# A change to a kernel

A Trainium2 kernel in raw Bass. Each change is traced through the code before it is run; then its result is given, and at the end why.

## The inputs

From the reference program:

~~~python
kernel_name = 'mk_adaln_d1_jaxref_r4_bd0e4c'
~~~

The reference program's inputs, by name, type and shape:

~~~text
L0_attn_hidden_states: float32 [4, 1024, 256]
L0_attn_Wq: float32 [256, 256]
L0_attn_Wk: float32 [256, 256]
L0_attn_Wv: float32 [256, 256]
L0_attn_Wg: float32 [256, 256]
L0_attn_Wo: float32 [256, 256]
L0_attn_lepe_w: float32 [256, 1, 5]
L0_attn_lepe_b: float32 [256]
L0_ffn_router_weight: float32 [32, 256]
L0_ffn_e_score_bias: float32 [32]
L0_ffn_gate_up_proj: float32 [32, 256, 256]
L0_ffn_down_proj: float32 [32, 256, 128]
L0_ffn_shared_gate_w: float32 [256, 256]
L0_ffn_shared_up_w: float32 [256, 256]
L0_ffn_shared_down_w: float32 [256, 256]
L0_c: float32 [4, 256]
L0_wmod: float32 [256, 1536]
~~~

## The kernel

This version passes the check below. Parts that the changes do not touch are left out, as marked.

~~~python
from contextlib import ExitStack
import numpy as np
import concourse.bass as bass
from concourse import mybir
F32 = mybir.dt.float32
I32 = mybir.dt.int32
U32 = mybir.dt.uint32
ALU = mybir.AluOpType
ACT = mybir.ActivationFunctionType
AX_X = mybir.AxisListType.X
PE, DVE, ACTE = mybir.EngineType.PE, mybir.EngineType.DVE, mybir.EngineType.Activation
P = 128
B, S, D = 4, 1024, 256
H, DK = 8, 32
HW = DK // 2
C = D // P
HC = H // C
VW = P + 2
TILES = S // P
HALF = 512
HALVES = S // HALF
TPH = HALF // P
PAIRS = TILES // 2
T = B * S
NT = T // P
TAPS = 5
PAD = TAPS // 2
E, I, TOPK = 32, 128, 6
WCOLS = C * 2 * I + D
# ... lines 30 to 36 left out
ROW = D + 2 * E
REGION = T + P
BLOCKS = T * TOPK // P + E
OUT_ROWS = TOPK * T
BUF = 8
SHIFTS = [1, 2, 4, 8, 16]
# ... lines 43 to 56 stand in the diff
    with ctx:
        def sb(name, shape, dt=F32):
            return ctx.enter_context(nc.sbuf_tensor(name, shape, dt))
        def psum(name, shape):
            return ctx.enter_context(nc.psum_tensor(name, shape, F32))
        def sem(name):
            return ctx.enter_context(nc.semaphore(name))
        rows = nc.dram_tensor("expert_rows", ((E + 1) * REGION, ROW), F32, kind="Internal").ap()
        h2_cols = nc.dram_tensor("h2_cols", (PARTS - 2, P, C, HALF), F32, kind="Internal").ap()
        outs = nc.dram_tensor("expert_outs", (OUT_ROWS, D), F32, kind="Internal").ap()
        ps_narrow = psum("ps_narrow", [P, 2, 512])
        ps_wide = psum("ps_wide", [P, 2, 2, 512])
        ps_kv = psum("ps_kv", [P, C, 512])
# ... lines 70 to 72 left out
        ident = cst[:, 0:P]
# ... lines 74 to 77 left out
        rcst = sb("rcst", [P, 2 * P + E + TILES + BLOCKS + 1])
        before = rcst[:, 0:P]
# ... lines 80 to 95 stand in the diff
            n = int(np.prod(shape))
            o = at[0] if overlay is None else overlay
            if overlay is None:
                at[0] += n
            assert o + n <= ARENA, (o, n)
            v = arena[0:rows_, o:o + n]
            if len(shape) == 2:
                v = v.rearrange("p (a b) -> p a b", a=shape[0])
            if len(shape) == 3:
                v = v.rearrange("p (a b c) -> p a b c", a=shape[0], b=shape[1])
            return v
        wall = take(E, WCOLS)
        wall_end = at[0]
        at[0] = 0
        fin = [[take(PART, D) for _ in range(TOPK)] for _ in range(FIN)]
        assert at[0] <= wall_end
        at[0] = 0
# ... lines 113 to 120 left out
        EARLY = at[0] // WCOLS
# ... lines 122 to 146 left out
        h1_at = at[0]
        h1t = take(C, S)
        rden_x = take(TILES, P, overlay=h1_at, rows_=TILES * H)
        at[0] = max(at[0], wall_end)
        wr = take(C, E)
        h2t_at = at[0]
        h2t = take(C, S)
        yb = take(BUF, D, overlay=h2t_at)
        h2_at = at[0]
# ... lines 156 to 164 stand in the diff
        gate_tmp = take(2, D, overlay=hrow_at)
        routing_at = at[0]
        ebias = take(E)
        neg_mean = [take(TILES) for _ in range(2)]
# ... lines 169 to 173 left out
        logit_at = at[0]
        logit = take(TILES, E)
# ... lines 176 to 191 stand in the diff
        hmid = take(2, P)
        at[0] = max(at[0], routing_end)
# ... lines 194 to 213 stand in the diff
        s_h2p = [sem(f"s_h2_part_in{i}") for i in range(PARTS)]
        s_out = sem("s_out_written")
# ... lines 216 to 218 left out
        s_link = sem("s_dve_link")
# ... lines 220 to 225 left out
        s_qkp, s_vp, s_gp = sem("s_qk_projected"), sem("s_vt_projected"), sem("s_g_projected")
# ... lines 227 to 233 left out
        s_rdb = sem("s_rden_broadcast")
# ... lines 235 to 238 left out
        s_x2 = sem("s_x2_added")
# ... lines 240 to 243 left out
        s_tap, s_hrow = sem("s_first_tap"), sem("s_rows_copied")
        s_mask, s_rank, s_taken, s_slot = sem("s_chosen"), sem("s_ranked"), sem("s_ranks_taken"), sem("s_slots")
        s_sg, s_sgs = sem("s_shared_gate"), sem("s_shared_silu")
        s_su, s_sm = sem("s_shared_up"), sem("s_shared_mid")
        s_sd, s_sx = sem("s_shared_down"), sem("s_shared_added")
        s_cnt, s_nb, s_end, s_cmp, s_find = (sem("s_counted"), sem("s_blocks_of"), sem("s_ends"), sem("s_compared"),
                                             sem("s_found"))
        s_table = sem("s_table")
        s_xb = [sem(f"s_block_in{i}") for i in range(BUF)]
# ... lines 253 to 255 left out
        s_y, s_yc = sem("s_down"), sem("s_down_weighted")
        s_dest = sem("s_dest")
        s_put = [sem(f"s_outputs_put{i}") for i in range(BUF)]
# ... lines 259 to 266 stand in the diff
        GATES = 2 * D
        MOD_LOADS = [(ct, c_t), (wmod[:, :, 0:GATES], w_mod[:, :, 0:GATES])]
        PROJ_LOADS = [(cst[:], consts), (wq, w_q), (wk, w_k), (rdim, rope_dim), (wv, w_v), (wg, w_g),
                      (wmod[:, :, GATES:], w_mod[:, :, GATES:])]
        LOADS = [(rcst[:], rank_consts), (wo, w_o), (lw, lepe_w), (lb, lepe_b), (wr, w_router), (ebias, e_bias)]
        SHARED_LOADS = [(wsg, w_sg), (wsu, w_su), (wsd, w_sd)]
# ... lines 273 to 279 stand in the diff
        def expert_of(engine, j):
            return nc.values_load(table[0:1, 0, bass.ds(j, 1)], engines=(engine,), min_val=0, max_val=E - 1,
                                  skip_runtime_bounds_check_because="the table's experts are kept under E when it is made")
        @block.sync
        def _(sp):
            sp.dma_start(x2[:, 0:TILES, :], x_v[0]).then_inc(s_x_first, 16)
            for dst, src in MOD_LOADS:
                sp.dma_start(dst, src).then_inc(s_w_mod, 16)
            for dst, src in PROJ_LOADS:
                sp.dma_start(dst, src).then_inc(s_w_proj, 16)
            for dst, src in LOADS:
                sp.dma_start(dst, src).then_inc(s_w, 16)
            for b in range(1, B):
                sp.dma_start(x2[:, b * TILES:(b + 1) * TILES, :], x_v[b]).then_inc(s_x_rest, 16)
            sp.wait_ge(s_pad_row, 1)
            sp.dma_start(rows[E * REGION:E * REGION + P, :], pad_row[:]).then_inc(s_stored, 16)
            def keep_h2(b):
                sp.wait_ge(s_h2t, (b + 1) * PAIRS)
                for hf in range(HALVES):
                    sp.dma_start(h2_cols[b * HALVES + hf], h2t[:, :, hf * HALF:(hf + 1) * HALF]).then_inc(s_stored, 16)
            for dst, src in SHARED_LOADS:
                sp.dma_start(dst, src).then_inc(s_shared_in, 16)
            def load_h2(i):
                sp.dma_start(shared_in[i], h2_cols[ORDER[i]]).then_inc(s_h2p[i], 16)
# ... lines 304 to 334 stand in the diff
                    at_row = sp.value_load(table[0:1, 1, bass.ds(j, 1)], min_val=0, max_val=E * REGION)
# ... lines 336 to 345 stand in the diff
            sp.wait_ge(s_y, BLOCKS)
            for n in range(PARTS):
                if n >= FIN:
                    sp.wait_ge(s_res, n - FIN + 1)
                first = ORDER[n] * PART * P
# ... lines 351 to 375 stand in the diff
                pool.wait_ge(s_yc, j + 1)
# ... lines 377 to 382 stand in the diff
            act.wait_ge(s_w_mod, WAIT_MOD)
            nc.scalar.activation(sc, ct, ACT.Silu).then_inc(s_cond, 1)
            def alone(n):
                nc.scalar.copy(spare_a[:, n:n + 1], spare_a[:, 3:4])
            def norm_sums(norm, b, dump):
                for t in range(TILES):
                    if norm == 1 and t % TPH == 0:
                        act.wait_ge(s_x2, b * HALVES + t // TPH + 1)
# ... lines 391 to 398 left out
                for t in range(TILES):
                    last = nc.scalar.activation(dump[:, t:t + 1, :], x2[:, bass.ds(b * TILES + t, 1), :], ACT.Square,
                                                bias=neg_mean[norm][:, t:t + 1], accum_out=squares[norm][:, t:t + 1])
                last.then_inc(s_squares[norm], 1)
            def shared_silu(i):
# ... lines 404 to 411 stand in the diff
            def body(b, front, back, follows):
                def copy_h1(b, p):
# ... lines 414 to 419 left out
                def copy_kv(p):
                    act.wait_ge(s_kvt, b * PAIRS + p + 1)
                    nc.scalar.copy(k_sb[:, 2 * p:2 * p + 2, :], ps_wide[:, p % 2, 0].rearrange("p (t d) -> p t d", d=D))
                    nc.scalar.copy(v_sb[:, 2 * p:2 * p + 2, :, 0:P],
                                   ps_wide[:, p % 2, 1].rearrange("p (t c n) -> p t c n", c=C, n=P)).then_inc(s_kvc, 1)
                def copy_vt(hf, slot):
                    act.wait_ge(s_vp, b * HALVES + hf + 1)
# ... lines 427 to 430 left out
                def copy_g(hf, slot):
                    act.wait_ge(s_gp, b * HALVES + hf + 1)
                    nc.scalar.copy(gt[:, :, hf * HALF:(hf + 1) * HALF], ps_wide[:, slot]).then_inc(s_g, 1)
# ... lines 434 to 437 left out
                if back:
                    act.wait_ge(s_hrow, b)
# ... lines 440 to 442 left out
                if front:
                    copy_vt(0, 0)
# ... lines 445 to 451 stand in the diff
                    copy_vt(1, 0)
                    act.wait_ge(s_vt, b * HALVES + HALVES)
                    for c in range(C):
                        last = nc.scalar.activation(lepe[:, c], vt[:, c, 0:S], ACT.Identity, bias=lb[:, c:c + 1],
# ... lines 456 to 458 left out
                if back:
                    act.wait_ge(s_stored, 16 + (b - 1) * (16 * HALVES))
                    for p in range(PAIRS):
                        act.wait_ge(s_tr2, (b - 1) * PAIRS + p + 1)
# ... lines 463 to 470 stand in the diff
                if front:
                    for p in range(PAIRS - 1):
# ... lines 473 to 482 left out
                if front:
                    act.wait_ge(s_vsum, b + 1)
                    for hf in range(HALVES):
                        act.wait_ge(s_num, b * HALVES + hf + 1)
# ... lines 487 to 499 left out
            def copy_block(j, u, early):
# ... lines 501 to 503 left out
                nc.scalar.copy(xbt[:, u % 2, :], ps_narrow[:, u % 2, 0:C * P]).then_inc(s_xbc, 1)
            def silu(j, u, early):
# ... lines 506 to 508 left out
                nc.scalar.activation(hsil[:, u % 2, :], ps_wide[:, 0, u % 2, 0:P], ACT.Silu).then_inc(s_hs, 1)
            def copy_weights(j, u, early):
# ... lines 511 to 513 left out
                nc.scalar.copy(wgu[:, u % 4:u % 4 + 1, :], wall[:, bass.ds(e, 1), 0:DOWN]).then_inc(s_wgu, 1)
            def steps(g, first, last):
                for u in range(UNROLL):
                    j = g * UNROLL + u
                    if not (last and u == UNROLL - 1):
                        copy_block(j + 1, u + 1, first and u == 0)
                    if not (last and u >= UNROLL - 3):
                        copy_weights(j + 3, u + 3, first and u == 0)
                    silu(j, u, first and u < 2)
# ... lines 523 to 541 stand in the diff
        @block.tensor
        def _(pe):
            mm = nc.tensor.matmul
# ... lines 545 to 568 left out
            def shared_gate(i):
                if i not in (2, 3):
                    pe.wait_ge(s_h2p[i], 16)
                if i:
                    pe.wait_ge(s_sgs, i)
                else:
                    pe.wait_ge(s_shared_in, 16 * len(SHARED_LOADS))
                    pe.wait_ge(s_x2, B * HALVES - 1)
                shared(wsg, i, 0, s_sg)
            def shared_up(i):
                if i:
                    pe.wait_ge(s_sm, i)
                else:
                    pe.wait_ge(s_x2, B * HALVES)
                shared(wsu, i, 1, s_su)
            def shared_down(i):
                pe.wait_ge(s_sm, i + 1)
                if i:
                    pe.wait_ge(s_sx, i)
                for t in range(PART):
                    for c in range(C):
# ... lines 590 to 595 stand in the diff
                    for i in range(2):
                        for c in range(C):
                            last = nc.tensor.transpose(ps_narrow[:, p % 2, c * 2 * P + i * P:c * 2 * P + (i + 1) * P],
                                                       src[:, 2 * p + i, c * P:(c + 1) * P], ident)
# ... lines 600 to 622 left out
                def rank():
                    pe.wait_ge(s_mask, b)
                    mm(ps_narrow[:, 1, 0:TILES * E], before, mask, start=True, stop=False)
                    mm(ps_narrow[:, 1, 0:TILES * E], ones, seen[:, 0:TILES, :], start=False, stop=True).then_inc(s_rank, 1)
                first = isinstance(b, int) and b == 0
                hurry = front and back and not follows
                if front:
# ... lines 630 to 636 left out
                    if later:
                        pe.wait_ge(s_x2, b * HALVES - 1)
                    project(wq, h1t, 0, 0, s_qkp)
                    if later:
                        pe.wait_ge(s_x2, b * HALVES)
# ... lines 642 to 651 left out
                    pe.wait_ge(s_vt, b * HALVES + 1)
                    project(wq, h1t, 1, 0, s_qkp)
                    pe.wait_ge(s_g, b * HALVES + 1)
# ... lines 655 to 663 left out
                if not front:
                    shared_gate(0)
                    shared_up(0)
                    shared_gate(1)
                if back:
# ... lines 669 to 674 stand in the diff
                        elif front:
                            pe.wait_ge(s_h1, b * PAIRS + 3 + p)
                        turn(h2, s_h2, s_tr2, (b - 1) * PAIRS, p)
# ... lines 678 to 686 left out
                if front:
                    pe.wait_ge(s_qk, b * 4 + 4)
                    for p in range(PAIRS):
                        if p == 0:
                            pe.wait_ge(s_vt, b * HALVES + 2)
                        elif p == 1:
                            pe.wait_ge(s_g, b * HALVES + 2)
# ... lines 694 to 696 left out
                if front:
                    if first:
                        pe.wait_ge(s_mod_row, B)
# ... lines 700 to 716 left out
                if front:
# ... lines 718 to 722 left out
                    def broadcast(hf):
                        for m in range(C):
                            last = mm(ps_wide[:, hf, m], head_rows[:, m * P:(m + 1) * P],
                                      rden_x[:, hf * TPH:(hf + 1) * TPH, :], start=True, stop=True)
                        last.then_inc(s_rdb, 1)
                    numerators(0)
# ... lines 729 to 734 stand in the diff
                    shared_gate(2)
                    shared_down(1)
                    shared_up(2)
                if front:
                    pe.wait_ge(s_rdx, b + 1)
# ... lines 740 to 745 stand in the diff
                    if p >= 2:
# ... lines 747 to 751 left out
                if front:
# ... lines 753 to 758 stand in the diff
                if front:
# ... lines 760 to 780 stand in the diff
                if not early:
# ... lines 782 to 796 left out
            def down(j, e, u, early):
                pe.wait_ge(s_hm, j + 1)
                if not early:
                    pe.wait_ge(s_yc, j - 1)
                mm(ps_wide[:, 1, u % 2, 0:D], hmid[:, u % 2, :], wall[:, bass.ds(e, 1), DOWN:DOWN + D],
                   start=True, stop=True).then_inc(s_y, 1)
            def steps(g, first, last):
                for u in range(UNROLL):
                    j = g * UNROLL + u
                    if not (last and u == UNROLL - 1):
                        turn_block(j + 1, g * LAPS + (u + 1) // BUF, (u + 1) % BUF, first and u == 0)
                    gate_up(j, u, first and u < 2)
                    if not (first and u < 1):
                        down(j - 1, expert_of(PE, j - 1), (u - 1) % 2, first and u < 3)
# ... lines 811 to 844 stand in the diff
                dve.wait_ge(s_squares[norm], b + 1)
                link(v.tensor_scalar(rs_v, squares[norm], 1.0 / D, EPS, ALU.mult, ALU.add))
                link(v.tensor_scalar(rs_y.bitcast(I32), rs_v.bitcast(I32), -0.5, RSQRT_SEED, ALU.mult, ALU.add))
# ... lines 848 to 851 left out
            def first_norm(b):
# ... lines 853 to 857 left out
                v.tensor_copy(mod_bcol[:, :, None], mod_col[:, :, bass.ds(b, 1)]).then_inc(s_bcol, 1)
            v.memset(spare_a[:], 0.0).then_inc(s_spare, 1)
# ... lines 860 to 863 left out
            v.memset(score[:, :, E:E + 2], SENTINEL).then_inc(s_slot, 1)
# ... lines 865 to 867 left out
            v.memset(v_sb[:, :, :, P:VW], 1.0).then_inc(s_hrow, 1)
            inverse_roots(0, 0)
            dve.wait_ge(s_cond, 1)
            v.tensor_copy(sc_b, sc.rearrange("p c b -> p (c b)")[:, :, None].to_broadcast([P, C * B, P])).then_inc(s_cond_spread, 1)
# ... lines 872 to 877 left out
            v.tensor_scalar(pad_row[:, D + E:ROW], pad_no.to_broadcast([P, E]), float(OUT_ROWS - T), None,
                            ALU.add).then_inc(s_pad_row, 1)
            v.tensor_scalar(tok, tok0, -float(T), None, ALU.add)
            dve.wait_ge(s_w_proj, WAIT_PROJ)
            def mod_rows(b):
# ... lines 883 to 892 left out
                v.tensor_scalar(mod_row[:, b, 2, :], ps_kv[:, 1, 0:D], 1.0, None, ALU.add).then_inc(s_mod_row, 1)
            def gate_of(n):
                return mod_row[:, n * PART // TILES, 3:4, :].to_broadcast([P, PART, D])
            def shared_mid(i):
                dve.wait_ge(s_sgs, i + 1)
                dve.wait_ge(s_su, i + 1)
                v.tensor_tensor(mid[i], mid[i], ps_wide[:, 1], ALU.mult).then_inc(s_sm, 1)
            def shared_add(i):
                dve.wait_ge(s_sd, i + 1)
# ... lines 902 to 904 left out
                v.tensor_tensor(part, part, by_tile, ALU.add).then_inc(s_sx, 1)
            def body(b, front, back, follows):
                a = b - 1
                def rotate(hf, slot, n):
# ... lines 909 to 916 left out
                    v.tensor_tensor(turned, ps_wide[:, slot], rdim[:, 1:2, cols].to_broadcast([P, C, HALF]),
                                    ALU.mult).then_inc(s_qkread, 1)
                    dve.wait_ge(s_qkread, b * 4 + n)
                    if not is_q:
                        v.tensor_tensor(kt[:, 0, cols], straight[:, 0], turned[:, 1], ALU.subtract)
                        v.tensor_tensor(kt[:, 1, cols], straight[:, 1], turned[:, 0], ALU.add).then_inc(s_qk, 1)
# ... lines 923 to 928 left out
                def add_o(hf):
                    dve.wait_ge(s_wo, b * HALVES + hf + 1)
                    part = x2[:, bass.ds(b * TILES + hf * TPH, TPH), :]
                    v.tensor_tensor(part, part, ps_wide[:, hf].rearrange("p a (t d) -> p (a t) d", d=D), ALU.add).then_inc(s_x2, 1)
                def softmax():
# ... lines 934 to 936 left out
                    v.tensor_tensor(logit, lg, mx[:, :, None].to_broadcast(wide), ALU.subtract).then_inc(s_lgm, 1)
# ... lines 938 to 958 left out
                def take_ranks():
                    dve.wait_ge(s_rank, b)
                    v.tensor_tensor(comb, ps_narrow[:, 1, 0:TILES * E].rearrange("p (t e) -> p t e", e=E),
                                    base1[:, None, :].to_broadcast(wide), ALU.add).then_inc(s_taken, 1)
# ... lines 963 to 969 stand in the diff
                    link(last)
                    v.tensor_scalar(slot_i[:, :, 0:TOPK], slot8[:, :, 0:TOPK], -1.0, None, ALU.add)
                    link(v.tensor_tensor(comb, prob, mask, ALU.mult))
# ... lines 973 to 981 left out
                    v.tensor_scalar(tok, tok, float(S), None, ALU.add).then_inc(s_slot, 1)
# ... lines 983 to 1023 left out
                if front:
                    v.tensor_tensor(wo_g, wo, mod_row[:, bass.ds(b, 1), 0, :].to_broadcast([P, C, D]), ALU.mult).then_inc(s_wg, 1)
                    dve.wait_ge(s_tap, b + 1)
                    v.tensor_tensor(vsum, vsum_h[:, :, 0], vsum_h[:, :, 1], ALU.add).then_inc(s_vsum, 1)
                    convolve(range(1, 2) if first else range(1, TAPS))
                hurry = front and back and not follows
# ... lines 1030 to 1052 left out
                if front:
# ... lines 1054 to 1059 left out
                    dve.wait_ge(s_rdt, b + 1)
                    v.tensor_tensor(rden_x, ps_narrow[0:TILES * H, 0:1, 0:P].to_broadcast([TILES * H, TILES, P]),
# ... lines 1062 to 1067 stand in the diff
                    take_ranks()
                if not front:
                    shared_mid(1)
                    slots()
                if front:
                    for hf in range(HALVES):
                        cols = slice(hf * HALF, (hf + 1) * HALF)
                        dve.wait_ge(s_numc, b * HALVES + hf + 1)
                        dve.wait_ge(s_rdb, b * HALVES + hf + 1)
                        v.tensor_tensor(num[:, hf], num[:, hf], ps_wide[:, hf], ALU.mult).then_inc(s_rdread, 1)
                        dve.wait_ge(s_rdread, b * HALVES + hf + 1)
                        if hf == 0:
                            dve.wait_ge(s_conv, b + 1)
                        link(v.tensor_tensor(num[:, hf], num[:, hf], lepe[:, :, cols], ALU.add))
# ... lines 1082 to 1120 stand in the diff
                    dve.wait_ge(s_y, j - 1)
                v.tensor_tensor(hmid[:, u % 2, :], hsil[:, u % 2, :], ps_wide[:, 0, u % 2, P:2 * P], ALU.mult).then_inc(s_hm, 1)
            def weigh(j, e, n, u):
                if not (isinstance(n, int) and n == 0):
                    dve.wait_ge(s_put[u % BUF], n * 16)
                v.tensor_copy(dest[:, u % BUF:u % BUF + 1], xb[:, u % BUF, bass.ds(e + D + E, 1)]).then_inc(s_dest, 1)
                dve.wait_ge(s_y, j + 1)
                v.tensor_scalar(yb[:, u % BUF, :], ps_wide[:, 1, u % 2, 0:D], xb[:, u % BUF, bass.ds(e + D, 1)], None,
                                ALU.mult).then_inc(s_yc, 1)
            def steps(g, first, last):
                expert = {}
                if not first:
                    expert[-1] = expert_of(DVE, g * UNROLL - 1)
                for u in range(UNROLL):
                    j = g * UNROLL + u
                    expert[u] = expert_of(DVE, j)
                    middle(j, u, first and u < 2)
                    if not (first and u < 1):
                        weigh(j - 1, expert[u - 1], g * LAPS + (u - 1) // BUF, (u - 1) % UNROLL)
                return expert
            G = BLOCKS // UNROLL
            shared_add(1)
            for i in range(2, BEFORE):
# ... lines 1144 to 1150 stand in the diff
            def finish(n):
                dve.wait_ge(s_fin[n], 16 * len(BY_DVE))
                f = fin[n % FIN]
                part = x2[:, ORDER[n] * PART:(ORDER[n] + 1) * PART, :]
# ... lines 1155 to 1161 stand in the diff
            for n in range(PARTS):
                i = BEFORE + n
                if BEFORE < i <= PARTS:
# ... lines 1165 to 1221 left out
~~~

## The check

Each version is built for the chip and then run in the instruction-level simulator with its race detector on. The run must end, and the outputs must be finite and agree with the reference within bounds. A version can fail by a data race, a semaphore race, a deadlock, NaN or inf, wrong values, a read of memory that it has not written, or a refusal by the build. The simulator fills memory that was never written with NaN and refuses most reads of bytes that still belong to an earlier tile.

## Change 1, to the kernel above

~~~diff
--- before.py
+++ after.py
@@ -43,14 +43,16 @@
 LEAD = SHIFTS[-1]
 ROUNDS = BLOCKS // BUF
 FIN = 4
+AHEAD = 6
 BY_DVE, BY_PE = [0, 1, 2], [3, 4, 5]
 LAPS = 2
 UNROLL = LAPS * BUF
 PART = TPH
 PARTS = NT // PART
 ORDER = [0, 1, PARTS - 2, PARTS - 1] + list(range(2, PARTS - 2))
-BEFORE = 7
-LINKS = 63
+BEFORE = 4
+FULL = (T - S) * TOPK // P - E
+assert FULL == BLOCKS // 2 and FULL % UNROLL == 0
 def adaln_block_kernel(nc, x, w_q, w_k, w_v, w_g, w_o, lepe_w, lepe_b, w_router, e_bias, w_experts,
                        w_sg, w_su, w_sd, c_t, w_mod, rope_dim, consts, rank_consts, out):
     ctx = ExitStack()
@@ -80,16 +82,17 @@
         ones = rcst[:, P:2 * P]
         base1 = rcst[:, 2 * P:2 * P + E]
         tok0 = rcst[:, 2 * P + E:2 * P + E + TILES]
-        block_no = rcst[0:E, 2 * P + E + TILES:2 * P + E + TILES + BLOCKS]
+        block_no = rcst[0:E, 2 * P + E + TILES:2 * P + E + TILES + FULL]
+        ended = rcst[0:E, 2 * P + E + TILES + FULL:2 * P + E + TILES + 2 * FULL]
         pad_no = rcst[:, 2 * P + E + TILES + BLOCKS:2 * P + E + TILES + BLOCKS + 1]
         pad_row = sb("pad_row", [P, ROW])
         seen = sb("seen", [P, TILES + 1, E])
-        ecol = sb("ecol", [E, 4])
-        ecol_i = sb("ecol_i", [E, 2], I32)
+        ecol = sb("ecol", [E, 8])
+        ecol_i = sb("ecol_i", [E, 4], I32)
         table = sb("table", [1, 2, BLOCKS], I32)
         pad_f = sb("pad_f", [1, E])
         pad_at = sb("pad_at", [1, E], I32)
-        ARENA = 38620
+        ARENA = 38608
         arena = sb("arena", [P, ARENA])
         at = [0]
         def take(*shape, overlay=None, rows_=P):
@@ -156,9 +159,7 @@
         h2 = take(TILES, D)
         wgu = take(4, DOWN, overlay=h2_at)
         hrow_at = at[0]
-        hrow = take(TILES, ROW)
-        xb = take(BUF, ROW, overlay=hrow_at)
-        assert BUF <= TILES
+        hrow_odd = take(TILES, ROW)
         wmod = take(C, MOD, overlay=h2t_at)
         sc_b = take(C * B, P, overlay=h2t_at + C * MOD)
         assert C * MOD + C * B * P <= C * S + TILES * D
@@ -176,16 +177,18 @@
         prob = take(TILES, E)
         psm = take(TILES)
         score = take(TILES, E + 2)
+        left_at = at[0]
         left = take(TILES, E + 2)
         top8 = take(TILES, 8)
         comb = take(TILES, E)
+        counted_at = at[0]
         counted = [take(TILES, LEAD + E) for _ in range(3)]
         mask = counted[0][:, :, LEAD:]
         slot8 = take(TILES, 8)
         tok = take(TILES)
-        tab_f = take(3, BLOCKS, overlay=logit_at, rows_=1)
-        after_blk = take(BLOCKS, overlay=logit_at + 3 * BLOCKS, rows_=E)
-        assert logit_at + 4 * BLOCKS <= at[0]
+        tab_of = [take(3, FULL, overlay=left_at, rows_=1), take(3, FULL, overlay=counted_at, rows_=1)]
+        started = take(FULL, overlay=counted_at + 3 * FULL, rows_=E)
+        assert left_at + 3 * FULL <= left_at + TILES * (E + 2) + TILES * 8
         routing_end, at[0] = at[0], routing_at
         xbt = take(2, C * P)
         hsil = take(2, P)
@@ -194,20 +197,27 @@
         wsg = take(C, D)
         wsu = take(C, D)
         wsd = take(C, D)
-        from_dram = [take(C, HALF) for _ in range(2)]
-        shared_in = from_dram + [h2t[:, :, hf * HALF:(hf + 1) * HALF] for hf in range(HALVES)] + from_dram * 2
-        own = take(C, HALF)
-        at_rows = [take(C, HALF, overlay=h2_at + i * C * HALF) for i in range(2)]
-        LATE = -(-C * HALF // WCOLS)
-        mid = [own, take(C, HALF, overlay=(E - LATE) * WCOLS)] + (at_rows + [own]) * 2
-        slot_i = sb("slot_i", [P, TILES, 8], U32)
-        spare_v, spare_a, spare_p = sb("spare_v", [P, 1]), sb("spare_a", [P, 4]), sb("spare_p", [P, 2])
-        s_held, s_spare = sem("s_gpsimd_held"), sem("s_spare_zeroed")
+        ring_at = at[0]
+        xb = take(BUF, ROW)
+        hrow_even = take(TILES, ROW, overlay=ring_at)
+        assert BUF == TILES
+        at[0] = max(at[0], ring_at + 3 * C * HALF)
+        hrows = [hrow_even, hrow_odd]
+        LATE_AT = h1_at - C * HALF
+        LATE = E - LATE_AT // WCOLS
+        late = [take(C, HALF, overlay=LATE_AT + i * C * HALF) for i in range(3)]
+        after_rows = [take(C, HALF, overlay=hrow_at + i * C * HALF) for i in range(2)]
+        shared_in = ([late[2], late[1]] + [h2t[:, :, hf * HALF:(hf + 1) * HALF] for hf in range(HALVES)] + after_rows * 2)
+        mid = ([late[0], late[2]] + [take(C, HALF, overlay=h2_at + i * C * HALF) for i in range(2)]
+               + [take(C, HALF, overlay=ring_at + i * C * HALF) for i in range(3)] + [take(C, HALF, overlay=h2t_at)])
+        slots_i = [sb(f"slot_i{n}", [P, TILES, TOPK], U32) for n in range(2)]
+        spare_v, spare_a = sb("spare_v", [P, 1]), sb("spare_a", [P, 4])
+        s_spare = sem("s_spare_zeroed")
         dest = sb("dest", [P, BUF], U32)
         s_w_mod, s_w_proj, s_w = sem("s_modulation_in"), sem("s_projections_in"), sem("s_weights_in")
         s_x_first, s_x_rest = sem("s_x_first_in"), sem("s_x_rest_in")
         s_stored = sem("s_padding_block_and_h2_stored")
-        s_scat = sem("s_rows_scattered")
+        s_scat = [sem(f"s_rows_scattered{b}") for b in range(B)]
         s_pad = sem("s_padding_written")
         s_wall = sem("s_experts_in")
         s_shared_in = sem("s_shared_weights_in")
@@ -259,8 +269,6 @@
         s_fin = [sem(f"s_outputs_in{i}") for i in range(PARTS)]
         s_fin_pe = [sem(f"s_outputs_in_for_tensor{i}") for i in range(PARTS)]
         s_acc, s_res = sem("s_planes_summed"), sem("s_result")
-        def summed(n):
-            return ps_wide[:, 0] if n % 2 else ps_narrow
         block = ctx.enter_context(nc.Block())
         x_v = x.rearrange("b (t p) d -> b p t d", p=P)
         out_v = out.rearrange("b (t p) d -> p (b t) d", p=P)
@@ -273,7 +281,7 @@
         WAIT_MOD, WAIT_PROJ, WAIT_W = 16 * len(MOD_LOADS), 16 * len(PROJ_LOADS), 16 * len(LOADS)
         def rounds(engine, body):
             body(0, True, False, True)
-            with engine.Fori(1, B - 1) as b:
+            for b in range(1, B - 1):
                 body(b, True, True, True)
             body(B - 1, True, True, False)
             body(B, False, True, False)
@@ -304,31 +312,23 @@
             for b in range(B - 1):
                 keep_h2(b)
             sp.wait_ge(s_stored, 16 + 16 * (B - 1) * HALVES)
-            for i in (0, 1):
-                load_h2(i)
+            sp.wait_ge(s_gp, B * HALVES)
+            load_h2(0)
             sp.wait_ge(s_kv, B)
             sp.wait_ge(s_conv, B)
-            sp.wait_ge(s_scat, (B - 2) * (16 * TILES * TOPK))
-            for e in range(E - LATE):
-                if e == EARLY:
-                    sp.wait_ge(s_x2, B * HALVES)
+            for e in range(EARLY):
                 sp.dma_start(wall[:, e], w_experts[:, e]).then_inc(s_wall, 16)
-            for i in (4, 5):
-                sp.wait_ge(s_su, i - 3)
-                load_h2(i)
+            sp.wait_ge(s_rdb, B * HALVES)
+            load_h2(1)
+            sp.wait_ge(s_x2, B * HALVES)
+            for e in range(EARLY, E - LATE):
+                sp.dma_start(wall[:, e], w_experts[:, e]).then_inc(s_wall, 16)
             sp.wait_ge(s_sd, 2)
             for e in range(E - LATE, E):
                 sp.dma_start(wall[:, e], w_experts[:, e]).then_inc(s_wall, 16)
-            sp.wait_ge(s_table, 1)
-            for e in range(E):
+            def write_padding(e):
                 first = sp.value_load(pad_at[0:1, e:e + 1], min_val=0, max_val=E * REGION - P)
                 sp.dma_start(rows[bass.ds(first, P), :], pad_row[:]).then_inc(s_pad, 16)
-                if e == E // 2:
-                    sp.wait_ge(s_su, 5)
-                    load_h2(6)
-            sp.wait_ge(s_table, 2)
-            sp.wait_ge(s_pad, 16 * E)
-            sp.wait_ge(s_scat, 16 * NT * TOPK)
             def load_blocks(g, first_round):
                 for u in range(BUF):
                     j = g * BUF + u
@@ -336,10 +336,28 @@
                     if not first_round:
                         sp.wait_ge(s_yc, j - BUF + 1)
                     sp.dma_start(xb[:, u, :], rows[bass.ds(at_row, P), :]).then_inc(s_xb[u], 16)
+            HALFWAY = FULL // BUF
+            PADS = 4
+            first_padded = HALFWAY - 2 - E // PADS
+            sp.wait_ge(s_table, 1)
+            for b in range(B - 1):
+                sp.wait_ge(s_scat[b], 16 * TILES * TOPK)
             load_blocks(0, True)
-            sp.wait_ge(s_su, 6)
-            load_h2(7)
-            with sp.Fori(1, ROUNDS) as g:
+            for g in range(1, HALFWAY):
+                load_blocks(g, False)
+                at_expert = (g - first_padded) * PADS
+                if 0 <= at_expert < E:
+                    if at_expert == 0:
+                        sp.wait_ge(s_table, 2)
+                    for e in range(at_expert, at_expert + PADS):
+                        write_padding(e)
+            sp.wait_ge(s_table, 3)
+            sp.wait_ge(s_pad, 16 * E)
+            sp.wait_ge(s_scat[B - 1], 16 * TILES * TOPK)
+            load_blocks(HALFWAY, False)
+            for i in (BEFORE, BEFORE + 1):
+                load_h2(i)
+            with sp.Fori(HALFWAY + 1, ROUNDS) as g:
                 load_blocks(g, False)
             for u in range(BUF):
                 sp.wait_ge(s_put[u], 16 * ROUNDS)
@@ -351,25 +369,23 @@
                 for k in BY_PE + BY_DVE:
                     sp.dma_start(fin[n % FIN][k], outs[k * T + first:k * T + first + PART * P, :].rearrange(
                         "(t p) d -> p t d", p=P)).then_inc(s_fin_pe[n] if k in BY_PE else s_fin[n], 16)
+                if n in (1, 2):
+                    sp.wait_ge(s_su, BEFORE + n)
+                    load_h2(BEFORE + 1 + n)
         @block.gpsimd
         def _(pool):
-            def hold(n):
-                pool.wait_ge(s_held, n + 1)
-                nc.gpsimd.tensor_tensor(spare_p[:, 0:1], spare_p[:, 1:2], spare_p[:, 1:2], ALU.add).then_inc(s_held, 1)
-            nc.gpsimd.memset(spare_p[:], 0.0).then_inc(s_held, 1)
             last_row = nc.gpsimd.to_reg(E * REGION - 1)
             last_out = nc.gpsimd.to_reg(OUT_ROWS - 1)
-            with pool.Fori(0, B) as b:
+            def scatter_row(b, n):
+                t, k = n // TOPK, n % TOPK
+                nc.gpsimd.indirect_dma_start(rows, bass.IndirectOffsetOnAxis(ap=slots_i[b % 2][:, t, k:k + 1], axis=0),
+                                             hrows[b % 2][:, t, :], None, bounds_check=last_row,
+                                             oob_is_err=True).then_inc(s_scat[b], 16)
+            for b in range(B):
                 pool.wait_ge(s_slot, b + 2)
                 pool.wait_ge(s_hrow, b + 2)
-                hold(2 * b)
-                for t in range(TILES):
-                    for k in range(TOPK):
-                        nc.gpsimd.indirect_dma_start(rows, bass.IndirectOffsetOnAxis(ap=slot_i[:, t, k:k + 1], axis=0),
-                                                     hrow[:, t, :], None, bounds_check=last_row,
-                                                     oob_is_err=True).then_inc(s_scat, 16)
-                pool.wait_ge(s_scat, (b + 1) * (16 * TILES * TOPK))
-                hold(2 * b + 1)
+                for n in range(TILES * TOPK if b < B - 1 else AHEAD):
+                    scatter_row(b, n)
             for j in range(BLOCKS):
                 u = j % BUF
                 pool.wait_ge(s_dest, j + 1)
@@ -377,6 +393,9 @@
                 nc.gpsimd.indirect_dma_start(outs, bass.IndirectOffsetOnAxis(ap=dest[:, u:u + 1], axis=0),
                                              yb[:, u, :], None, bounds_check=last_out,
                                              oob_is_err=False).then_inc(s_put[u], 16)
+                n = AHEAD + j // 2
+                if j % 2 and n < TILES * TOPK:
+                    scatter_row(B - 1, n)
         @block.scalar
         def _(act):
             act.wait_ge(s_spare, 1)
@@ -404,8 +423,6 @@
                 act.wait_ge(s_sg, i + 1)
                 if i == 2:
                     act.wait_ge(s_hrow, B + 1)
-                if i >= 4:
-                    act.wait_ge(s_sd, i - 3 if i > 4 else 1)
                 nc.scalar.activation(mid[i], ps_wide[:, 0], ACT.Silu).then_inc(s_sgs, 1)
             act.wait_ge(s_x_first, 16)
             norm_sums(0, 0, lepe_rows)
@@ -445,7 +462,7 @@
                     copy_g(0, 1)
                 if follows:
                     act.wait_ge(s_x_rest, 16 * (B - 1))
-                    if not isinstance(b, int):
+                    if b:
                         act.wait_ge(s_o, b * HALVES)
                     norm_sums(0, b + 1, lepe_rows)
                 if front:
@@ -463,8 +480,10 @@
                         nc.scalar.copy(h2t[:, :, p * 2 * P:(p + 1) * 2 * P],
                                        ps_narrow[:, p % 2].rearrange("p (c n) -> p c n", c=C)).then_inc(s_h2t, 1)
                 def copy_rows():
-                    act.wait_ge(s_held, 2 * b - 1)
-                    nc.scalar.copy(hrow[:, :, 0:D], h2).then_inc(s_hrow, 1)
+                    a = b - 1
+                    if a >= 2:
+                        act.wait_ge(s_scat[a - 2], 16 * TILES * TOPK)
+                    nc.scalar.copy(hrows[a % 2][:, :, 0:D], h2).then_inc(s_hrow, 1)
                 def exponentials():
                     act.wait_ge(s_lgm, b)
                     nc.scalar.activation(prob, logit, ACT.Exp).then_inc(s_exp, 1)
@@ -523,19 +542,26 @@
             G = BLOCKS // UNROLL
             act.wait_ge(s_wall, 16 * E)
             act.wait_ge(s_sd, BEFORE)
+            act.wait_ge(s_slot, B + 1)
             for j in range(3):
                 copy_weights(j, j, True)
             copy_block(0, 0, True)
             steps(0, True, False)
-            with act.Fori(1, G - 1) as g:
+            for g in range(1, G // 2):
+                steps(g, False, False)
+            with act.Fori(G // 2, G - 1) as g:
                 steps(g, False, False)
             steps(G - 1, False, True)
             def put_out(n):
                 act.wait_ge(s_res, n + 1)
                 tiles = slice(ORDER[n] * PART, (ORDER[n] + 1) * PART)
                 act.dma_start(out_v[:, tiles, :], x2[:, tiles, :]).then_inc(s_out, 16)
+            act.wait_ge(s_yc, BLOCKS)
             for n in range(PARTS):
                 if BEFORE + n < PARTS:
+                    if BEFORE + n == PARTS - 1:
+                        for u in range(BUF):
+                            act.wait_ge(s_put[u], 16 * ROUNDS)
                     shared_silu(BEFORE + n)
                 put_out(n)
             act.wait_ge(s_out, 16 * PARTS)
@@ -590,6 +616,25 @@
                         last = mm(ps_kv[:, t // 2, (t % 2) * D:(t % 2 + 1) * D], mid[i][:, c, t * P:(t + 1) * P],
                                   wsd[:, c, :], start=(c == 0), stop=(c == C - 1))
                 last.then_inc(s_sd, 1)
+            def count(late_half, ps):
+                pe.wait_ge(s_slot, B + late_half)
+                last = mm(ps[0:E, 1, 0:1], seen[:, 0, :], ones[:, 0:1], start=True, stop=True)
+                if late_half:
+                    last = mm(ps[0:1, 1, E:2 * E], ones[:, 0:1], seen[:, 0, :], start=True, stop=True)
+                last.then_inc(s_cnt, 1)
+            def starts(late_half, ps):
+                pe.wait_ge(s_nb, late_half + 1)
+                mm(ps[0:E, 1, 1:2], before[0:E, 0:E], ecol[:, 4 * late_half:4 * late_half + 1], start=True,
+                   stop=True).then_inc(s_end, 1)
+            def find(late_half, ps):
+                pe.wait_ge(s_cmp, late_half + 1)
+                mm(ps[0:1, 1, P:P + FULL], ones[0:E, 0:1], ended, start=True, stop=True)
+                if late_half:
+                    mm(ps[0:1, 1, 2 * P:2 * P + FULL], ecol[:, 3:4], ended, start=True, stop=False)
+                    last = mm(ps[0:1, 1, 2 * P:2 * P + FULL], ecol[:, 6:7], started, start=False, stop=True)
+                else:
+                    last = mm(ps[0:1, 1, 2 * P:2 * P + FULL], ecol[:, 0:1], ended, start=True, stop=True)
+                last.then_inc(s_find, 1)
             def body(b, front, back, follows):
                 def turn(src, ready, done, first, p):
                     pe.wait_ge(ready, first + p + 1)
@@ -669,6 +714,7 @@
                     if not front:
                         pe.wait_ge(s_rdx, b)
                         pe.wait_ge(s_taken, b)
+                        pe.wait_ge(s_table, 1)
                     for p in range(PAIRS):
                         if p >= 2:
                             pe.wait_ge(s_h2t, (b - 1) * PAIRS + p - 1)
@@ -729,6 +775,8 @@
                     pe.wait_ge(s_rden, b + 1)
                     nc.tensor.transpose(ps_narrow[:, 0, 0:P], rden, ident).then_inc(s_rdt, 1)
                     numerators(1)
+                if hurry:
+                    count(0, ps_narrow)
                 if back and not hurry:
                     rank()
                 if not front:
@@ -740,6 +788,8 @@
                     broadcast(0)
                     pe.wait_ge(s_numc, b * HALVES + 1)
                     broadcast(1)
+                if hurry:
+                    starts(0, ps_narrow)
                 def turn_next(p):
                     if p == 1 and back:
                         pe.wait_ge(s_taken, b + 1)
@@ -753,6 +803,8 @@
                     pe.wait_ge(s_wg, b + 1)
                     pe.wait_ge(s_o, b * HALVES + 1)
                     project_out(0)
+                if hurry:
+                    find(0, ps_narrow)
                 if follows:
                     turn_next(2)
                     turn_next(3)
@@ -760,21 +812,12 @@
                     pe.wait_ge(s_o, b * HALVES + 2)
                     project_out(1)
             rounds(pe, body)
-            pe.wait_ge(s_slot, B + 1)
-            mm(ps_narrow[0:E, 0, 0:1], seen[:, TILES, :], ones[:, 0:1], start=True, stop=True)
-            mm(ps_narrow[0:1, 0, E:2 * E], ones[:, 0:1], seen[:, TILES, :], start=True, stop=True).then_inc(s_cnt, 1)
-            pe.wait_ge(s_nb, 1)
-            mm(ps_narrow[0:E, 1, 0:1], before[0:E, 0:E], ecol[:, 1:2], start=True, stop=True).then_inc(s_end, 1)
-            pe.wait_ge(s_cmp, 1)
-            mm(ps_narrow[0:1, 0, 0:BLOCKS], ones[0:E, 0:1], after_blk[:], start=True, stop=True)
-            mm(ps_narrow[0:1, 0, 256:256 + BLOCKS], ecol[:, 1:2], after_blk[:], start=True, stop=True).then_inc(s_find, 1)
             for i in range(2, BEFORE):
                 if i + 1 < BEFORE:
                     shared_gate(i + 1)
                 shared_down(i)
                 if i + 1 < BEFORE:
                     shared_up(i + 1)
-            pe.wait_ge(s_table, 2)
             pe.wait_ge(s_wall, 16 * E)
             def turn_block(j, n, u, early):
                 pe.wait_ge(s_xb[u], (n + 1) * 16)
@@ -811,34 +854,43 @@
             G = BLOCKS // UNROLL
             turn_block(0, 0, 0, True)
             steps(0, True, False)
-            with pe.Fori(1, G - 1) as g:
+            pe.wait_ge(s_sx, BEFORE)
+            count(1, ps_kv)
+            for g in range(1, G // 2):
+                steps(g, False, False)
+                if g == 1:
+                    starts(1, ps_kv)
+                if g == 2:
+                    find(1, ps_kv)
+            with pe.Fori(G // 2, G - 1) as g:
                 steps(g, False, False)
             steps(G - 1, False, True)
             down(BLOCKS - 1, expert_of(PE, BLOCKS - 1), (BLOCKS - 1) % 2, False)
             pe.wait_ge(s_yc, BLOCKS)
-            for i in range(BEFORE, PARTS):
-                shared_gate(i)
-                shared_up(i)
-                shared_down(i)
+            pe.wait_ge(s_table, 3)
             for n in range(PARTS):
+                i = BEFORE + n
+                if i < PARTS:
+                    shared_gate(i)
+                    shared_up(i)
                 pe.wait_ge(s_fin_pe[n], 16 * len(BY_PE))
-                if n >= 2:
-                    pe.wait_ge(s_res, n - 1)
-                elif n:
-                    pe.wait_ge(s_sm, PARTS)
+                if n:
+                    pe.wait_ge(s_res, n)
                 for a in range(2):
                     for k in BY_PE:
-                        last = mm(summed(n)[:, a], ident, fin[n % FIN][k][:, 2 * a:2 * a + 2, :], start=(k == BY_PE[0]),
+                        last = mm(ps_narrow[:, a], ident, fin[n % FIN][k][:, 2 * a:2 * a + 2, :], start=(k == BY_PE[0]),
                                   stop=(k == BY_PE[-1]))
                 last.then_inc(s_acc, 1)
+                if i < PARTS:
+                    shared_down(i)
         @block.vector
         def _(dve):
             v = nc.vector
-            linked = [0, 0]
+            linked = [0]
             def link(ins):
                 ins.then_inc(s_link, 1)
-                linked[1] += 1
-                dve.wait_ge(s_link, linked[0] + linked[1])
+                linked[0] += 1
+                dve.wait_ge(s_link, linked[0])
             def alone():
                 v.memset(spare_v[:], 0.0)
             def inverse_roots(norm, b):
@@ -963,7 +1015,9 @@
                     dve.wait_ge(s_taken, b + 1)
                     link(v.tensor_tensor(comb, comb, mask, ALU.mult))
                 def slots():
-                    dve.wait_ge(s_held, 2 * a + 1)
+                    if a >= 2:
+                        dve.wait_ge(s_scat[a - 2], 16 * TILES * TOPK)
+                    hrow, slot_i = hrows[a % 2], slots_i[a % 2]
                     v.tensor_copy(seen[:, 0, :], seen[:, TILES, :])
                     for t in range(TILES):
                         last = v.max(slot8[:, t, :], comb[:, t, :])
@@ -1062,6 +1116,8 @@
                                     tile_mask[:, :, None].to_broadcast([TILES * H, TILES, P]), ALU.mult).then_inc(s_rdx, 1)
                     if first:
                         convolve(range(3, TAPS))
+                if hurry:
+                    count_blocks(0, ps_narrow)
                 if not front:
                     shared_add(0)
                 if back and not hurry:
@@ -1082,39 +1138,52 @@
                         if hf == 0:
                             dve.wait_ge(s_g, b * HALVES + HALVES)
                         v.tensor_tensor(num[:, hf], num[:, hf], gt[:, :, cols], ALU.mult).then_inc(s_o, 1)
+                        if hurry and hf == 0:
+                            compare_blocks(0, ps_narrow)
                 if front:
                     add_o(0)
+                    if hurry:
+                        make_table(0, ps_narrow)
                     add_o(1)
                 if back and follows:
                     slots()
-            linked[:] = [linked[1], 0]
-            body(0, True, False, True)
-            start = linked[0] + linked[1]
-            with dve.Fori(1, B - 1) as b:
-                linked[:] = [(b - 1) * LINKS + start, 0]
-                body(b, True, True, True)
-                assert linked[1] == LINKS, linked[1]
-            linked[:] = [start + (B - 2) * LINKS, 0]
-            body(B - 1, True, True, False)
-            body(B, False, True, False)
-            dve.wait_ge(s_cnt, 1)
-            ei = ecol_i
-            v.tensor_tensor(pad_f[:], ps_narrow[0:1, 0, E:2 * E], base1[0:1, :], ALU.add)
-            link(v.tensor_scalar(ei[:, 0:1], ps_narrow[0:E, 0, 0:1], float(P - 1), None, ALU.add))
-            link(v.tensor_scalar(ei[:, 1:2], ei[:, 0:1], P.bit_length() - 1, None, ALU.arith_shift_right))
-            v.tensor_copy(ecol[:, 1:2], ei[:, 1:2]).then_inc(s_nb, 1)
-            v.tensor_scalar(pad_at[:], pad_f[:], -1.0, None, ALU.add).then_inc(s_table, 1)
-            dve.wait_ge(s_end, 1)
-            link(v.tensor_tensor(ecol[:, 2:3], ps_narrow[0:E, 1, 0:1], ecol[:, 1:2], ALU.add))
-            v.tensor_scalar(after_blk[:], block_no, ecol[:, 2:3], None, ALU.is_ge).then_inc(s_cmp, 1)
-            dve.wait_ge(s_find, 1)
-            f_e, f_before = ps_narrow[0:1, 0, 0:BLOCKS], ps_narrow[0:1, 0, 256:256 + BLOCKS]
-            v.tensor_scalar(table[:, 0, :], f_e, float(E - 1), None, ALU.min)
-            link(v.scalar_tensor_tensor(tab_f[:, 0, :], f_before, -1.0, block_no[0:1, :], ALU.mult, ALU.add))
-            link(v.tensor_scalar(tab_f[:, 1, :], tab_f[:, 0, :], float(P), None, ALU.mult))
-            link(v.scalar_tensor_tensor(tab_f[:, 2, :], f_e, float(REGION), tab_f[:, 1, :], ALU.mult, ALU.add))
-            v.tensor_scalar(table[:, 1, :], tab_f[:, 2, :], float(E * REGION), None, ALU.min).then_inc(s_table, 1)
-            dve.wait_ge(s_table, 2)
+            def count_blocks(late_half, ps):
+                dve.wait_ge(s_cnt, late_half + 1)
+                ei = ecol_i[:, 2 * late_half:2 * late_half + 2]
+                if late_half:
+                    link(v.tensor_tensor(pad_f[:], ps[0:1, 1, E:2 * E], base1[0:1, :], ALU.add))
+                    v.tensor_scalar(pad_at[:], pad_f[:], -1.0, None, ALU.add).then_inc(s_table, 1)
+                link(v.tensor_scalar(ei[:, 0:1], ps[0:E, 1, 0:1], float(P - 1 if late_half else 0), None, ALU.add))
+                link(v.tensor_scalar(ei[:, 1:2], ei[:, 0:1], P.bit_length() - 1, None, ALU.arith_shift_right))
+                if late_half:
+                    link(v.tensor_copy(ecol[:, 3:4], ei[:, 1:2]))
+                    v.tensor_tensor(ecol[:, 4:5], ecol[:, 3:4], ecol[:, 2:3], ALU.subtract).then_inc(s_nb, 1)
+                else:
+                    v.tensor_copy(ecol[:, 0:1], ei[:, 1:2]).then_inc(s_nb, 1)
+            def compare_blocks(late_half, ps):
+                dve.wait_ge(s_end, late_half + 1)
+                if late_half:
+                    link(v.tensor_copy(ecol[:, 7:8], ps[0:E, 1, 1:2]))
+                    link(v.tensor_tensor(ecol[:, 5:6], ecol[:, 7:8], ecol[:, 4:5], ALU.add))
+                    v.tensor_scalar(started, block_no, ecol[:, 7:8], None, ALU.is_ge)
+                    v.tensor_scalar(ended, block_no, ecol[:, 5:6], None, ALU.is_ge).then_inc(s_cmp, 1)
+                else:
+                    link(v.tensor_tensor(ecol[:, 1:2], ps[0:E, 1, 1:2], ecol[:, 0:1], ALU.add))
+                    v.tensor_scalar(ended, block_no, ecol[:, 1:2], None, ALU.is_ge).then_inc(s_cmp, 1)
+                    link(v.tensor_scalar(ecol[:, 2:3], ps[0:E, 1, 1:2], -1.0, float(FULL), ALU.mult, ALU.add))
+                    link(v.tensor_scalar(ecol[:, 2:3], ecol[:, 2:3], 0.0, None, ALU.max))
+                    link(v.tensor_tensor(ecol[:, 2:3], ecol[:, 2:3], ecol[:, 0:1], ALU.min))
+                    v.tensor_scalar(ecol[:, 6:7], ecol[:, 2:3], -1.0, None, ALU.mult)
+            def make_table(late_half, ps):
+                dve.wait_ge(s_find, late_half + 1)
+                tab_f, to = tab_of[late_half], slice(late_half * FULL, (late_half + 1) * FULL)
+                f_e, f_before = ps[0:1, 1, P:P + FULL], ps[0:1, 1, 2 * P:2 * P + FULL]
+                v.tensor_scalar(table[:, 0, to], f_e, float(E - 1), None, ALU.min)
+                link(v.scalar_tensor_tensor(tab_f[:, 0, :], f_before, -1.0, block_no[0:1, :], ALU.mult, ALU.add))
+                link(v.tensor_scalar(tab_f[:, 1, :], tab_f[:, 0, :], float(P), None, ALU.mult))
+                link(v.scalar_tensor_tensor(tab_f[:, 2, :], f_e, float(REGION), tab_f[:, 1, :], ALU.mult, ALU.add))
+                v.tensor_scalar(table[:, 1, to], tab_f[:, 2, :], float(E * REGION), None, ALU.min).then_inc(s_table, 1)
+            rounds(dve, body)
             def middle(j, u, early):
                 dve.wait_ge(s_hs, j + 1)
                 if not early:
@@ -1144,7 +1213,15 @@
                 shared_mid(i)
                 shared_add(i)
             steps(0, True, False)
-            with dve.Fori(1, G - 1) as g:
+            count_blocks(1, ps_kv)
+            for g in range(1, G // 2):
+                steps(g, False, False)
+                if g == 1:
+                    compare_blocks(1, ps_kv)
+                if g == 2:
+                    make_table(1, ps_kv)
+            dve.wait_ge(s_table, 3)
+            with dve.Fori(G // 2, G - 1) as g:
                 steps(g, False, False)
             expert = steps(G - 1, False, True)
             weigh(BLOCKS - 1, expert[UNROLL - 1], ROUNDS - 1, UNROLL - 1)
@@ -1155,7 +1232,7 @@
                 link(v.tensor_tensor(f[0], f[0], f[1], ALU.add))
                 link(v.tensor_tensor(f[0], f[0], f[2], ALU.add))
                 dve.wait_ge(s_acc, n + 1)
-                link(v.tensor_tensor(f[0], f[0], summed(n)[:].rearrange("p a (t d) -> p (a t) d", d=D), ALU.add))
+                link(v.tensor_tensor(f[0], f[0], ps_narrow[:].rearrange("p a (t d) -> p (a t) d", d=D), ALU.add))
                 link(v.tensor_tensor(f[0], f[0], gate_of(ORDER[n]), ALU.mult))
                 dve.wait_ge(s_sx, n + 1)
                 v.tensor_tensor(part, part, f[0], ALU.add).then_inc(s_res, 1)
~~~

### Trace

1. Hunks in order.
   - Constants: AHEAD=6, BEFORE 7 to 4, LINKS dropped, FULL = 3072*6/128-32 = 112 = 224/2, and 112%16=0.
   - `block_no` is cut to 112 columns. `ended` takes the other 112 of `rcst`. `ecol` has 8 columns and `ecol_i` 4. ARENA is 38608.
   - Arena: `hrow_odd` sits at hrow_at and `hrow_even` shares bytes with `xb`. `tab_of`, `started`, `late`, `after_rows`, `mid`, `shared_in` and `slots_i` are placed anew. `s_scat` becomes one semaphore per batch.
   - `rounds` is unrolled in Python.
   - SP: load order, padding inside the first-half rounds, later `load_h2` calls. Pool: no holds, and batch 3 scatters interleave with output scatters.
   - ACT: waits on `s_scat[a-2]`, `s_slot` and `s_put`. PE: `count`, `starts`, `find` run twice (ps_narrow bank 1, then ps_kv bank 1), and the tail is interleaved. DVE: `count_blocks`, `compare_blocks`, `make_table` run twice.

2. Scratch. `tab_of[0]` is 3*112=336 columns, and left+top8 = 8*34+64 = 336, an exact fit. `tab_of[1]` plus `started` is 448 columns, inside `counted` (3*8*48=1152). The late tables run beside xbt, hsil and hmid, which cover 1024 columns from routing_at. The printed takes before counted_at add at least 32+16+256+256+8+272+272+64+256 = 1432, so these stay apart. Whether `left` keeps a once-set sentinel on partition 0 is in lines left out. The total arena size cannot be formed either.

3. Batch scatters. For a=0 and a=1 the two hrows are fresh. For a=2, ACT runs `act.wait_ge(s_scat[a - 2], 16 * TILES * TOPK)` and DVE runs the same wait before rewriting `hrow` and `slot_i`. Each batch posts 48*16=768, so only the full count passes. Batch 3 uses odd buffers: n=0..5 go first, then n=6+j//2 at odd j, ending at j=83 with n=47. Could SP wait for ever on `s_scat[B - 1]`? It waits after round 13 (blocks 104..111) is issued, and Pool needs only block 83, so no.

4. Ring bytes. `xb` overlays `hrow_even`, used by batches 0 and 2. SP waits on s_scat[0], [1] and [2] in full before `load_blocks(0, True)`. `after_rows` (2048 columns of the 2560 in hrow_odd) is loaded after s_scat[3]. Both are closed.

5. Shared expert. shared_in[0]=late[2] and mid[1]=late[2]: silu(1) waits s_sg>=2, and PE issues gate0, up0, gate1, with matmuls completing in order, so the input has been read. shared_in[1]=late[1] overlays rden_x, and SP waits s_rdb>=8 first. The last reader of the h1t half under late[2] is partly unprinted, since the g projection is in omitted lines. mid[2..3] lie on h2, and ACT waits s_hrow>=5. mid[4..6] lie on the ring after s_yc>=224. mid[7] lies on yb after every s_put reaches 448. in[6] reuses in[4] after s_su>=5, and in[7] reuses in[5] after s_su>=6.

6. Tail progress. n=0: PE gate4, up4, sum, down4. SP issues fin 0 and 1, waits s_su>=5 (met by up4) and loads in[6]. At n=2 it issues fin 2 and waits s_su>=6 (up5, PE n=1). No cycle appears.

7. Table arithmetic. The sum of floor(count/128) over experts is at least 144-32*127/128 > 112, so the first 112 blocks are full. `ecol[2]` = clip(112-start, 0, full) counts those consumed. Late: block number minus (ceil over ended, less used over started) = j-start_e+used_e, the right position. For slots past the end f_e=32 and the row is clipped to the padding region.

8. Table timing. s_table counts 1 (early table), 2 (pad_at), 3 (late table). SP: first_padded=14-2-8=4, so g=4..11 write experts 0..31. DVE computes pad_at after steps(0), needing blocks 0..15 only. ACT reaches table entry 112 near j=109. No direct guard for it is printed, but DVE builds that half after g=2 (j=47), and the block pipeline passes through DVE. DVE waits s_table>=3 before g=7. No `s_table>=1` wait stands on DVE, but PE waits it in body(4) before turning h2, and DVE later depends on those PE results.

9. Early PSUM use, body b=3. count(0) waits s_slot>=4 (memset plus slots 0,1,2) and writes ps_narrow[0:32,1,0:1]. DVE's reads for `ei` are linked before s_nb, and PE's starts(0) waits s_nb>=1, then writes column 1 of that bank. This pair is ordered.

10. Next pair: is every DVE read of column 1 over before `find(0)` writes? In `compare_blocks(0)` the order is: `link(v.tensor_tensor(ecol[:, 1:2], ps[0:E, 1, 1:2], ...))`, then `v.tensor_scalar(ended, ...).then_inc(s_cmp, 1)`, and only then `link(v.tensor_scalar(ecol[:, 2:3], ps[0:E, 1, 1:2], -1.0, float(FULL), ...))`. The last reads PSUM after the increment that releases PE.

11. PE side: `pe.wait_ge(s_o, b * HALVES + 1)`, project_out(0), then find(0) with `pe.wait_ge(s_cmp, late_half + 1)` and a matmul into ps[0:1,1,128:240], followed by [256:368]. The s_o wait is met by an increment before compare_blocks. s_cmp>=1 is met before the late read. No printed wait between them covers that read. `link` holds only DVE.

12. Do they share a bank? Both are ps_narrow index 1, 2 KiB, and partitions 0..31 and 0 are one quadrant. Bytes differ (column 1 against 128 onward), so the value of column 1 survives. The Trainium skill's PSUM page states that a TensorE write and a VectorE read on one bank and quadrant collide even at disjoint columns, and asks for a semaphore guard by bank. In time, project_out(0) starts about when DVE enters compare_blocks and probably outlasts three tiny DVE ops, so actual overlap may not occur. Order is by luck, not by a semaphore.

13. Late half: `link(v.tensor_copy(ecol[:, 7:8], ps[0:E, 1, 1:2]))` is the only PSUM read and precedes s_cmp. It is ordered. find's accumulating pair (start=True, stop=False, then start=False, stop=True) is adjacent, so no other start clears it.

14. After find(0): DVE's table reads end at s_table 1. PE's next ps_narrow turn is behind `pe.wait_ge(s_table, 1)`, and project_out(1) uses another tensor. count(1) on ps_kv waits s_sx>=4, and PE waits s_table>=3 before reusing ps_kv.

15. Weighing: arithmetic, semaphore totals and overlays hold where printed. The one unclosed place is the DVE read of ps_narrow bank 1 after s_cmp against find(0)'s write. A detector that judges PSUM by bank and by semaphore order should report it in body b=3. One that judges by bytes or by actual time overlap would let it through. The forecast is a data race, with substantial weight left on a pass.

Verdict before the run: it fails with a data race (chance of passing: 44 in 100).

### Result

The version failed with a data race.

~~~text
PsumBankConflict: PSUM bank conflict (core 0): PE WRITE(ps_narrow) and the earlier DVE READ(ps_narrow) both use PSUM bank 1, partitions 0-31, and nothing orders them: the earlier instruction is DVE instruction #601 and engine PE is only synchronized with DVE instructions through #600.
Prior Instruction I-12339 : DVE TensorScalarPtr out=[dt.float32@ecol_set+2:[[8, 32], [1, 1]]] in=[dt.float32@ps_narrow_set+513:[[1024, 32], [1, 1]], -1, 112] op0=AluOpType.mult reverse0=False op1=AluOpType.add reverse1=False apply_transpose=False is_tensor_scalar_addr=False is_scalar_tensor_tensor=False is_tensor_tensor_scan=False negate_second_output=False  update:S[s_dve_link]++1
Current Instruction I-7345 :  PE Matmult wait:S[s_compared]>=1 out=[dt.float32@ps_narrow_set+640:[[1024, 1], [1, 112]]] in=[dt.float32@rcst_set+408:[[521, 32], [1, 112]], dt.float32@rcst_set+128:[[521, 32], [1, 1]]] start_tensor_calc=True stop_tensor_calc=True tile_size=(32, 32) tile_position=(0, 0) 
~~~

## Trying a fix

Steps 10 to 12 found this. DVE #601 (I-12339) is the `ecol[:, 2:3]` read of ps_narrow+513; PE, I-7345, writes at +640 knowing DVE only through #600. All PSUM reads must precede `s_cmp`: one copy into `ecol[:, 7:8]`, as in the late half. No other printed read trails its release.

~~~diff
--- before.py
+++ after.py
@@ -1169,7 +1169,8 @@
                     v.tensor_scalar(ended, block_no, ecol[:, 5:6], None, ALU.is_ge).then_inc(s_cmp, 1)
                 else:
-                    link(v.tensor_tensor(ecol[:, 1:2], ps[0:E, 1, 1:2], ecol[:, 0:1], ALU.add))
+                    link(v.tensor_copy(ecol[:, 7:8], ps[0:E, 1, 1:2]))
+                    link(v.tensor_tensor(ecol[:, 1:2], ecol[:, 7:8], ecol[:, 0:1], ALU.add))
                     v.tensor_scalar(ended, block_no, ecol[:, 1:2], None, ALU.is_ge).then_inc(s_cmp, 1)
-                    link(v.tensor_scalar(ecol[:, 2:3], ps[0:E, 1, 1:2], -1.0, float(FULL), ALU.mult, ALU.add))
+                    link(v.tensor_scalar(ecol[:, 2:3], ecol[:, 7:8], -1.0, float(FULL), ALU.mult, ALU.add))
                     link(v.tensor_scalar(ecol[:, 2:3], ecol[:, 2:3], 0.0, None, ALU.max))
                     link(v.tensor_tensor(ecol[:, 2:3], ecol[:, 2:3], ecol[:, 0:1], ALU.min))
~~~

The only early PSUM read of column 1 is now linked before the `s_cmp` increment, so `find(0)` is ordered after it. Column 7 is otherwise used only by the late half, on DVE, and the values are unchanged. The extra link is counted by `linked[0]`, with no fixed total to break. The remaining risk is a later fault that this stop hid, such as the left-out readers under `late` or the padding and batch 3 scatters. Chance of passing: 77 in 100.

The patched version passed the check.

The run confirms that the order now holds in the simulator; the patched version was not run on a chip. The patch cures the fault: the copy is the only read of column 1 in the early half, and its `link` completes it before `s_cmp` can rise. It gives up no part of the change, only adds one linked DVE copy ahead of that increment. The printed lines show no other place to mend.

## Why change 1 failed

The deciding rule, that two engines must be kept apart by bank and quadrant rather than by address, comes from the Trainium skill's PSUM page. By that page, a chip run in which the two accesses overlap raises a collision error, and the read mostly returns wrong data. Before the change DVE read the result of the matmul that raises `s_end` once, linked ahead of `s_cmp`, and the matmuls that `s_cmp` released wrote `ps_narrow` index 0, another bank.

The trace in hindsight. The forecast was right, and by the real cause. Steps 10 to 12 decided it. One detail of step 8 is false: DVE's `pad_at` does not need "blocks 0..15 only". It waits for `count(1, ps_kv)`, which PE issues after `steps(0, True, False)`, and that call's last lap also runs `turn_block(j + 1, ...)` for block 16. SP loads block 16 in round 2, before its wait for `s_table` at 2 in round 4, so the step's conclusion stands. The result settles step 15's doubt: the checker judges two engines' accesses to PSUM by bank, 32-partition quadrant and order, not by bytes or actual overlap. Step 12's timing, that the projection "probably outlasts three tiny DVE ops", was a guess that no run measured. Steps 2, 5 and 8 rested partly on left-out lines: the sentinel in `left`, the last reader of `h1t`, and ACT's guard on the table. The patched version keeps all of these unchanged, so they brought no failure in its run.

To carry over. When one engine reads a PSUM bank before another engine writes it in the same 32-partition quadrant, check that some semaphore the writer waits on reaches the awaited count only after the last of those reads has completed, even where the columns are disjoint.
